# A change to a kernel

A Trainium2 kernel in raw Bass. Each change is traced through the code before it is run; then its result is given, and at the end why.

## The inputs

From the reference program:

~~~python
kernel_name = 'mk_recurrent_d2_jaxref_r8_86a2d3'
~~~

The reference program's inputs, by name, type and shape:

~~~text
L0_attn_x: float32 [8, 512, 128]
L0_attn_ln_w: float32 [4, 128]
L0_attn_ln_b: float32 [4, 128]
L0_attn_log_dt: float32 [4, 128]
L0_attn_A_re_log: float32 [4, 128, 32]
L0_attn_A_im: float32 [4, 128, 32]
L0_attn_C_re: float32 [4, 128, 32]
L0_attn_C_im: float32 [4, 128, 32]
L0_attn_D_skip: float32 [4, 128]
L0_attn_W_out: float32 [4, 256, 128]
L0_attn_b_out: float32 [4, 256]
L0_ffn_weight_fp8: float32 [128, 128]
L0_ffn_bias: float32 [128]
L0_ffn_input_scale: float32 [1]
L0_ffn_weight_scale: float32 [1]
L1_attn_time_decay: float32 [128, 1]
L1_attn_time_first: float32 [128, 1]
L1_attn_time_mix: float32 [1, 1, 128]
L1_attn_Wk: float32 [128, 128]
L1_attn_Wv: float32 [128, 128]
L1_attn_Wr: float32 [128, 128]
L1_attn_Wo: float32 [128, 128]
L1_ffn_gate_w: float32 [8, 128]
L1_ffn_shared_gate: float32 [256, 128]
L1_ffn_shared_up: float32 [256, 128]
L1_ffn_shared_down: float32 [128, 256]
L1_ffn_r_gate: float32 [8, 256, 128]
L1_ffn_r_up: float32 [8, 256, 128]
L1_ffn_r_down: float32 [8, 128, 256]
~~~

## The kernel

This version passes the check below. Parts that the changes do not touch are left out, as marked.

~~~python
from contextlib import ExitStack
import numpy as np
import concourse.bass as bass
from concourse import mybir
P = 128
ARENA = 30656
B, T, H = 8, 512, 128
C = T // P
NL, NM = 4, 32
NSMALL, NBIG = 32, 16
NPOW = NSMALL + NBIG
QH = 16
NQ = H // QH
# ... lines 14 to 19 stand in the diff
LN2_HI = 0.693145751953125
LN2_LO = float(np.log(2) - 0.693145751953125)
# ... lines 22 to 25 left out
AX = mybir.AxisListType.X
F32, BF16, I32, U32 = mybir.dt.float32, mybir.dt.bfloat16, mybir.dt.int32, mybir.dt.uint32
def ds(i, n=1):
    return bass.ds(i, n)
def build(nc, d):
    with ExitStack() as ctx:
        def sb(name, shape, dt=F32):
            return ctx.enter_context(nc.sbuf_tensor(name, shape, dt))
        def pb(name, shape):
            return ctx.enter_context(nc.psum_tensor(name, shape, F32))
        def sem(name):
            return ctx.enter_context(nc.semaphore(name))
        const = sb("const", [P, CW])
        ident = sb("ident", [P, P])
        spectra = sb("spectra", [P, NL, C, NK, H])
# ... lines 41 to 51 left out
        routed = sb("routed", [P, E * (2 * F + 2 * H)])
# ... lines 53 to 59 left out
        strict = const[:, 12 * P + T:12 * P + T + P]
        class Carve:
            def __init__(self, at):
                self.at = at
            def __call__(self, *shape):
                n = int(np.prod(shape))
                v = arena[:, self.at:self.at + n]
                self.at += n
                assert self.at <= ARENA
                if len(shape) == 1:
                    return v
                names = [chr(97 + i) for i in range(len(shape))]
                return v.rearrange(f"p ({' '.join(names)}) -> p {' '.join(names)}",
                                   **dict(zip(names, shape)))
        cut = Carve(0)
# ... lines 75 to 87 left out
        iota = cut(NPOW)
# ... lines 89 to 100 left out
        cut = Carve(0)
# ... lines 102 to 117 left out
        idle = sb("idle", [P, 4])
        assert cut.at <= kgen_end
        tmps, at = [None], 0
        for dist in range(1, C):
            n = (C - dist) * H
            tmps.append(tmp[:, at:at + NK * n].rearrange("p (k n) -> p k n", k=NK))
# ... lines 124 to 142 stand in the diff
        ek = cut(T)
        kv = cut(T)
# ... lines 145 to 150 left out
        tr = cut(T)
        tg = cut(T)
# ... lines 153 to 193 stand in the diff
        wts_in = sem("wts_in")
        x_in_s = sem("x_in_s")
        exps_ready = sem("exps_ready")
        iota_ready = sem("iota_ready")
# ... lines 198 to 235 left out
        glu_tanh = sem("glu_tanh")
# ... lines 237 to 243 stand in the diff
        small_w = sem("small_w")
# ... lines 245 to 249 left out
        xT_ready = sem("xT_ready")
        xm_step = sem("xm_step")
        kvr_psum = sem("kvr_psum")
        kmin_ready = sem("kmin_ready")
# ... lines 254 to 260 stand in the diff
        gu_psum = sem("gu_psum")
# ... lines 262 to 268 left out
        down_psum = sem("down_psum")
# ... lines 270 to 281 stand in the diff
        sil_ready = sem("sil_ready")
        hr_ready = sem("hr_ready")
        hr_turned = sem("hr_turned")
# ... lines 285 to 298 stand in the diff
            u = q % 2
            eng.wait_ge(v_ready, 2 * (q + 1))
            if q >= 2:
                eng.wait_ge(taps_psum, q - 1)
            for l in range(NL):
                rows = slice(NM * l, NM * (l + 1))
                if e is nc.scalar:
                    e.copy(vbd[rows, u, :, l, :], v[rows, u, :, :]).then_inc(done, 1)
# ... lines 307 to 312 left out
        def run_steps(eng, step, rstd0=None):
# ... lines 314 to 326 left out
        def run_batches(eng, batch):
            batch(0, 0)
            batch(1, 1)
            with eng.Fori(1, B // 2 - 1) as i:
                for u in range(2):
                    batch(2 * i + u, u)
            batch(B - 2, 0)
            batch(B - 1, 1)
# ... lines 335 to 347 stand in the diff
            return not isinstance(n, int) or n >= v
        @block.sync
        def _(sp):
            sp.dma_start(raw[:, 1:5, :], d["modes"]).then_inc(modes_in, 16)
            for l in range(NL):
                sp.dma_start(raw[NM * l:NM * (l + 1), 0, :],
                             d["log_dt"][l:l + 1, :].partition_broadcast(NM)).then_inc(modes_in, 16)
            sp.dma_start(const[:, :], d["const"]).then_inc(const_in, 16)
            sp.dma_start(ident[:, :], d["ident"]).then_inc(const_in, 16)
            sp.dma_start(ln_w_rows[:, :, :], d["ln_w"].partition_broadcast(P)).then_inc(rows_in, 16)
            sp.dma_start(d_row, d["d_skip"]).then_inc(rows_in, 16)
            sp.dma_start(cols[:, :], d["cols"]).then_inc(rows_in, 16)
            sp.dma_start(x_in, d["x"]).then_inc(x_in_s, 16)
            sp.dma_start(w_glu[:, :, :], d["w_glu"]).then_inc(wts_in, 16)
            sp.dma_start(biases_raw, d["biases"].partition_broadcast(3)).then_inc(wts_in, 16)
            sp.dma_start(w8[:, :], d["w8"]).then_inc(wts_in, 16)
            sp.dma_start(w_attn[:, :, :], d["w_attn"]).then_inc(wts_in, 16)
            sp.dma_start(w_gate[:, :], d["w_gate"]).then_inc(wts_in, 16)
            sp.dma_start(w_sgu[:, :, :], d["w_sgu"]).then_inc(wts_in, 16)
# ... lines 367 to 387 stand in the diff
            sp.wait_ge(out_s, 16 * B)
        @block.gpsimd
        def _(pool):
            pool.iota(iota[:, 0:NSMALL], pattern=[[1, NSMALL]], base=0, channel_multiplier=0,
# ... lines 392 to 410 stand in the diff
                for j, (lo, n) in enumerate(((0, NSMALL), (NSMALL, NBIG))):
                    pool.tensor_tensor(decay[:, cs, lo:lo + n],
                                       small[:, 1 + j, cs].unsqueeze(2).broadcast_to([P, H // 2, n]),
                                       iota[:, lo:lo + n].unsqueeze(1).broadcast_to([P, H // 2, n]),
# ... lines 415 to 470 left out
            def step(k, first, last):
                if not last:
                    rstd(lstats, lrstd, k + 2, k_par(k))
                if not first:
                    n = k - 2
                    pool.wait_ge(glu_ready, n + 1)
                    hb = h[:, ds(n % B), :, :].squeeze(1) if not isinstance(n, int) else h[:, n % B, :, :]
                    pool.tensor_tensor(hb, hb, prod[:, k_par(k), :, :], ALU.add).then_inc(h_ready, 1)
                if last and k < NL * B:
                    first_residual(k - (NL * B - 2))
                if last and 0 <= k - (NL * B - 1) < 2:
                    rstd(nstats, nrstd, k - (NL * B - 1), (k - (NL * B - 1)) % 2)
            run_steps(pool, step, rstd0=lambda n: rstd(lstats, lrstd, n, n % 2))
            def scaled(n, u):
                pool.wait_ge(mx_tanh, n + 1)
                pool.tensor_tensor(sc[:, u, 1, :], sc[:, u, 0, :], pconst[:, 5, :], ALU.mult).then_inc(sc_ready, 1)
# ... lines 487 to 495 stand in the diff
                    rstd(nstats, nrstd, n + 2, u)
                if follows(n, 1):
# ... lines 498 to 522 stand in the diff
            act.activation(dcol[:, 0:1], cols[:, 5:6], ACT.Exp).then_inc(dcols, 1)
            act.activation(dcol[:, 2:3], cols[:, 6:7], ACT.Exp).then_inc(dcols, 1)
            act.wait_ge(dcols, 1)
            act.activation(dcol[:, 1:2], dcol[:, 0:1], ACT.Exp, scale=-1.0).then_inc(dcols, 1)
            act.wait_ge(decay_ready, 1)
            act.activation(small[:, 9, :], small[:, 3, :], ACT.Sin, scale=TWO_PI).then_inc(small_sin, 1)
            act.activation(small[:, 10, :], small[:, 3, :], ACT.Sin, scale=TWO_PI / 2).then_inc(small_sin, 1)
# ... lines 530 to 599 left out
            def step(k, first, last):
                u = k_par(k)
                if not last or k + 1 < NL * B:
                    make_zn(k + 1, 1 - u)
                if not (isinstance(k, int) and (k < 1 or k > NL * B)):
                    n = k - 1
                    act.wait_ge(y_psum, n + 1)
                    if not (isinstance(n, int) and n < 2):
                        act.wait_ge(glu_psum, n - 1)
                    act.activation(y[:, 1 - u, :], ybank[1 - u][:, :], ACT.Gelu_apprx_tanh).then_inc(y_ready, 1)
                if not first:
                    n = k - 2
                    act.wait_ge(glu_psum, n + 1)
                    if not (isinstance(n, int) and n < 2):
                        act.wait_ge(glu_ready, n - 1)
                    act.activation(th[:, u, :, :],
                                   glbank[:, :, :].rearrange("p a (c o) -> p (a c) o", c=2)[:, :, H:2 * H],
                                   ACT.Tanh, scale=0.5).then_inc(glu_tanh, 1)
            run_steps(act, step)
# ... lines 619 to 632 stand in the diff
                    .then_inc(fo_ready, 1)
                act.wait_ge(attn_psum, n + 1)
                nc.scalar.copy(sa[:, ds(n), :, :].squeeze(1), ybank[1][:, :].rearrange("p (c h) -> p c h", c=C))\
# ... lines 636 to 641 left out
            def second(n, u):
# ... lines 643 to 649 left out
                def gate_tanh(f):
# ... lines 651 to 653 left out
                    act.activation(tg, glbank[:, 0, :], ACT.Tanh, scale=0.5).then_inc(tg_ready, 1)
# ... lines 655 to 659 left out
                if follows(n, 2):
                    norm1(n + 2, u)
                gate_tanh(1)
                if follows(n, 2):
# ... lines 664 to 690 stand in the diff
            for q in range(NQ):
                u = q % 2
                bank = (zbank if u == 0 else glbank)[0:NSMALL, 0:2, :]\
# ... lines 694 to 699 left out
                for c in range(QH):
                    pe.matmul(bank[:, c, :], pow_re[:, u, c, 0:NSMALL], vbd_re[:, u, c, :, :],
                              start=True, stop=False)
                    mm = pe.matmul(bank[:, c, :], pow_im[:, u, c, 0:NSMALL], vbd_im[:, u, c, :, :],
# ... lines 704 to 745 left out
            def step(k, first, last):
# ... lines 747 to 754 left out
                if not (isinstance(k, int) and (k < 1 or k > NL * B)):
# ... lines 756 to 762 left out
                    for c in range(C):
                        for m in range(NK):
                            mm = pe.matmul(ybank[1 - u][:, c * P:(c + 1) * P], acc[:, 1 - u, m, c * H:(c + 1) * H],
                                           inv[:, m, :], start=False, stop=(c == C - 1 and m == NK - 1))
                    mm.then_inc(y_psum, 1)
                if not first:
# ... lines 769 to 776 left out
                    for a in range(2):
                        pe.matmul(glbank[:, a, :], ones3[:, :], bg, start=True, stop=False)
                        for c in range(2):
                            mm = pe.matmul(glbank[:, a, c * 2 * H:(c + 1) * 2 * H],
                                           y[:, u, (2 * a + c) * P:(2 * a + c + 1) * P], wg,
                                           start=False, stop=(c == 1))
                    mm.then_inc(glu_psum, 1)
            run_steps(pe, step)
# ... lines 785 to 791 stand in the diff
            def logits(n, u):
                pe.wait_ge(xT_ready, n + 1)
                for c in range(C):
                    mm = pe.matmul(ybank[0][:, c * E:(c + 1) * E], xT[:, u, c * P:(c + 1) * P], w_gate[:, :],
                                   start=True, stop=True)
                mm.then_inc(logit_psum, 1)
            def kvr(n):
# ... lines 799 to 802 left out
                for m in range(3):
                    mm = pe.matmul(zbank[:, m, :], w_attn[:, m, :], xm, start=True, stop=True)
                mm.then_inc(kvr_psum, 1)
            def outputs(n, u):
# ... lines 807 to 809 left out
                for c in range(C):
                    for f in range(2):
                        mm = pe.matmul(xbank[:, c * H:(c + 1) * H], hs[:, u, f, c * P:(c + 1) * P], w_sd[:, f, :],
                                       start=(f == 0), stop=(f == 1))
                mm.then_inc(down_psum, 1)
                pe.wait_ge(rw_ready, n + 1)
                if at_least(n, 1):
                    pe.wait_ge(sa_ready, n)
                for c in range(C):
# ... lines 819 to 828 stand in the diff
                    if f or at_least(n, 1):
                        pe.wait_ge(ffn_step, 2 * (2 * n + f))
                    for m in range(2):
                        mm = pe.matmul(glbank[:, m, :], w_sgu[:, m, f * P:(f + 1) * P], xT[:, u, :],
                                       start=True, stop=True)
                    mm.then_inc(gu_psum, 1)
                gate_up(0)
                if follows(n, 1):
# ... lines 837 to 842 stand in the diff
                if follows(n, 2):
# ... lines 844 to 893 stand in the diff
            links = [0]
            def link(ins):
                links[0] += 1
                ins.then_inc(dve_chain, 1)
                dve.wait_ge(dve_chain, links[0])
            def tt(o, a, b, op):
                link(dve.tensor_tensor(o, a, b, op))
            def ts(o, a, s1, s2, op0, op1=None):
                link(dve.tensor_scalar(o, a, s1, s2, op0) if op1 is None
                     else dve.tensor_scalar(o, a, s1, s2, op0, op1))
            def stt(o, a, s, b, op0, op1):
                link(dve.scalar_tensor_tensor(out=o, in0=a, scalar=s, in1=b, op0=op0, op1=op1))
# ... lines 906 to 1124 left out
            link(dve.memset(s_num[:, 0:1], 0.0))
            link(dve.memset(s_den[:, 0:1], 0.0))
            def mix(n, u):
                dve.wait_ge(xT_ready, n + 1)
                dve.tensor_scalar(xm, xT[:, u, :], cols[:, 4:5], None, ALU.mult).then_inc(xm_step, 1)
# ... lines 1130 to 1171 stand in the diff
                dve.scalar_tensor_tensor(out=den, in0=ek, scalar=dcol[:, 2:3], in1=s_den[:, 0:T], op0=ALU.mult,
                                         op1=ALU.add).then_inc(wkv_step, 1)
                dve.wait_ge(wkv_step, w + 3)
                dve.scalar_tensor_tensor(out=num, in0=kv, scalar=dcol[:, 2:3], in1=s_num[:, 0:T], op0=ALU.mult,
# ... lines 1176 to 1257 stand in the diff
def constants():
# ... lines 1259 to 1315 left out
~~~

## The check

Each version is built for the chip and then run in the instruction-level simulator with its race detector on. The run must end, and the outputs must be finite and agree with the reference within bounds. A version can fail by a data race, a semaphore race, a deadlock, NaN or inf, wrong values, a read of memory that it has not written, or a refusal by the build. The simulator fills memory that was never written with NaN and refuses most reads of bytes that still belong to an earlier tile. The race detector takes semaphore waits and drains, with what follows from them, as order. Queue order serves between TensorE's matmuls and transposes, except in the row-tile case below; on another engine it does not order a compute instruction's write after an earlier compute instruction's read, whatever the distance. It also counts as data races, when nothing orders them, two engines on one PSUM bank and 32-partition quadrant, reads included; two matmuls from different row tiles of one tiling mode into one bank and quadrant; and two Pool instructions in which different Q7 cores both read or both write the same 16 partitions, the cores being counted from each operand's start partition. A wait on an engine's compute instruction covers its earlier compute instructions. Most reads of SBUF or PSUM bytes last written under another tensor's name are refused, padding included.

## Change 1, to the kernel above

~~~diff
--- before.py
+++ after.py
@@ -14,6 +14,8 @@
 NK = 3
 E, F = 8, 256
 NT = 40
+REGION = B * T + P
+XROW = H + 1
 FMAX8 = 448.0
 EPS = 1e-5
 TWO_PI = 6.283185
@@ -124,19 +126,16 @@
             at += NK * n
         stats = sb("stats", [P, 2, C, 6])
         rs = sb("rs", [P, 2, 8, C])
-        pconst = sb("pconst", [P, 6, C])
+        pconst = sb("pconst", [P, 7, C])
         x1 = x_again
         sa = g0
         fo = h
-        xs = spectra[:, :, :, :, :].rearrange("p a b c d -> p (a b c d)")[:, 0:B * T]\
-            .rearrange("p (b c h) -> p b c h", b=B, c=C)
-        l8_flat = spectra[:, :, :, :, :].rearrange("p a b c d -> p (a b c d)")[:, B * T:B * T + B * C * E]
-        l8 = l8_flat.rearrange("p (b c e) -> p b c e", b=B, c=C)
         cut = Carve(q8_at)
         sg = cut(T)
         xn1 = cut(2, C, H)
         xT = cut(2, T)
         xm = cut(T)
+        xs = cut(2, C, XROW)
         moe_at = cut.at
         cut = Carve(3 * B * T)
         kmin = cut(T)
@@ -153,41 +152,49 @@
         sl = cut(T)
         hs = cut(2, 2, T)
         assert cut.at <= q8_at
-        rt = Carve(3 * B * T)(6, B * C * E)
+        tile_tmp = Carve(3 * B * T)(2, NT, E)
         cut = Carve(moe_at)
         sil = cut(2, F)
         h_r = cut(2, F)
         xt_r = cut(2, P)
         hT_r = cut(2, 2 * P)
-        xtok = cut(2, P)
-        ytok = cut(2, P)
-        cut3 = Carve(3 * B * T)
-        gat = cut3(2, C, H)
-        tot = cut3(2, C, H)
-        oh16 = sb("oh16", [P, B * C * E], BF16)
+        xtok = cut(4, XROW)
+        ytok = cut(4, P)
+        gat = Carve(3 * B * T)(B, C, H)
+        assert 4 * B * T <= moe_at
+        lt = sb("lt", [P, C, E])
+        pick = sb("pick", [P, C, E])
+        oh16 = sb("oh16", [P, C * E], BF16)
+        cum16 = sb("cum16", [P, E], BF16)
+        count = sb("count", [P, E])
+        place = sb("place", [P, C, E])
+        region = sb("region", [P, E])
+        id_f = sb("id_f", [P, B * C])
+        ids = sb("ids", [P, 8], U32)
+        blank = sb("blank", [P, XROW])
         strict16 = sb("strict16", [P, P], BF16)
         ones16 = sb("ones16", [P, P], BF16)
         etab = sb("etab", [P, 6, E])
-        mx = sb("mx", [P, B, C])
-        emin = sb("emin", [P, B * C])
+        mx = sb("mx", [P, 2, C])
+        emin = sb("emin", [P, C])
         sc = sb("sc", [P, 2, 2, C])
-        slot_f = sb("slot_f", [P, B * C])
-        slot = sb("slot", [P, B * C], U32)
-        tile_f = rt[:, 5, :].rearrange("p (t e) -> p t e", e=E)
+        slot_f = sb("slot_f", [P, C])
+        slot = sb("slot", [P, 2, C], U32)
         tile_n = sb("tile_n", [P, NT])
+        tile_s = sb("tile_s", [P, NT])
         tile_e = sb("tile_e", [P, NT], I32)
+        tile_row = sb("tile_row", [P, NT], I32)
+        blank_row = sb("blank_row", [P, E], I32)
         iota_e = sb("iota_e", [P, E])
         iota_t = sb("iota_t", [P, NT])
         ones_e = sb("ones_e", [P, E])
-        run_mask = sb("run_mask", [P, E, B * C])
-        zero_tile = sb("zero_tile", [P, H])
         dcol = sb("dcol", [P, 4])
         zbank = pb("zbank", [P, NK, T])
         glbank = pb("glbank", [P, 2, T])
         ybank = [pb("ybank0", [P, T]), pb("ybank1", [P, T])]
         xbank = pb("xbank", [P, T])
-        x_sorted = nc.dram_tensor("x_sorted", [NT * P, H], F32).ap()
-        y_sorted = nc.dram_tensor("y_sorted", [NT * P, H], F32).ap()
+        x_sorted = nc.dram_tensor("x_sorted", [E * REGION + P, XROW], F32).ap()
+        y_routed = nc.dram_tensor("y_routed", [B * T + P, H], F32).ap()
         modes_in = sem("modes_in")
         const_in = sem("const_in")
         rows_in = sem("rows_in")
@@ -237,7 +244,7 @@
         glu_ready = sem("glu_ready")
         h_ready = sem("h_ready")
         zero_ready = sem("zero_ready")
-        zeros_out = sem("zeros_out")
+        blanks_out = sem("blanks_out")
         routed_in = sem("routed_in")
         x_again_in = sem("x_again_in")
         out_s = sem("out_s")
@@ -254,7 +261,7 @@
         ek_ready = sem("ek_ready")
         tr_ready = sem("tr_ready")
         logit_psum = sem("logit_psum")
-        logit_step = sem("logit_step")
+        place_step = sem("place_step")
         mx_tanh = sem("mx_tanh")
         sc_ready = sem("sc_ready")
         xs_ready = sem("xs_ready")
@@ -270,12 +277,13 @@
         fo_ready = sem("fo_ready")
         w_half = sem("w_half")
         route_step = sem("route_step")
-        oh_ready = sem("oh_ready")
+        masks_ready = sem("masks_ready")
         rank_psum = sem("rank_psum")
-        slot_ready = sem("slot_ready")
+        tables_ready = sem("tables_ready")
         pool_consts = sem("pool_consts")
-        scattered = sem("scattered")
-        tiles_in = [sem(f"tiles_in_{u}") for u in range(2)]
+        scattered = [sem(f"scattered_{u}") for u in range(2)]
+        tiles_in = [sem(f"tiles_in_{u}") for u in range(4)]
+        ids_ready = sem("ids_ready")
         tile_turned = sem("tile_turned")
         tile_copied = sem("tile_copied")
         gur_psum = sem("gur_psum")
@@ -285,14 +293,15 @@
         hT_ready = sem("hT_ready")
         y_r_psum = sem("y_r_psum")
         ytok_ready = sem("ytok_ready")
-        stored = [sem(f"stored_{u}") for u in range(2)]
-        gathered = [sem(f"gathered_{u}") for u in range(2)]
+        stored = [sem(f"stored_{u}") for u in range(4)]
+        routed_back = [sem(f"routed_back_{b}") for b in range(B)]
         tot_ready = sem("tot_ready")
         tot_silu = sem("tot_silu")
         final_step = sem("final_step")
         dcols = sem("dcols")
         RSTD = 11
         WKV = 7
+        PLACE = 12
         CONV = 7
         block = ctx.enter_context(nc.Block())
         def vbd_copies(eng, e, q, v, vbd, done):
@@ -335,13 +344,15 @@
         def follows(n, ahead):
             return not isinstance(n, int) or n + ahead < B
         def run_tiles(eng, step):
-            for k in range(6):
-                step(k, k % 2)
-            with eng.Fori(3, NT // 2) as i:
-                for u in range(2):
-                    step(2 * i + u, u)
-            for k in range(NT, NT + 4):
-                step(k, k % 2)
+            def at(k, u, rounds):
+                step(k, u, lambda back: rounds * 2 + (u - back) // 4)
+            for k in range(8):
+                at(k, k, 0)
+            with eng.Fori(1, NT // 8) as i:
+                for u in range(8):
+                    at(8 * i + u, u, i)
+            for k in range(NT, NT + 6):
+                at(k, k - NT, NT // 8)
         def live(k, back):
             return not isinstance(k, int) or 0 <= k - back < NT
         def at_least(n, v):
@@ -367,21 +378,30 @@
             sp.dma_start(w_sd[:, :, :], d["w_sd"]).then_inc(wts_in, 16)
             sp.wait_ge(kgen_idle, 1)
             sp.dma_start(x_again, d["x"]).then_inc(x_again_in, 16)
-            sp.wait_ge(pool_consts, 6)
-            sp.dma_start(x_sorted.rearrange("(t p) h -> p t h", p=P),
-                         zero_tile[:, :].unsqueeze(1).broadcast_to([P, NT, H])).then_inc(zeros_out, 16)
+            sp.wait_ge(pool_consts, 7)
+            sp.dma_start(x_sorted[E * REGION:, :], blank[:, :]).then_inc(blanks_out, 16)
             sp.wait_ge(g0_ready, B)
             sp.dma_start(routed[:, :], d["w_routed"]).then_inc(routed_in, 16)
-            sp.wait_ge(scattered, 16 * B * C)
-            def load(i, u, past):
-                if past:
-                    sp.wait_ge(tile_turned, i - 1)
-                sp.dma_start(xtok[:, u, :], x_sorted[ds(i * P, P), :]).then_inc(tiles_in[u], 16)
+            sp.wait_ge(tables_ready, 3)
+            for e in range(E):
+                row = sp.value_load(blank_row[0:1, e:e + 1], min_val=0, max_val=E * REGION - P)
+                sp.dma_start(x_sorted[ds(row, P), :], blank[:, :]).then_inc(blanks_out, 16)
+            sp.wait_ge(blanks_out, 16 * (E + 1))
             for u in range(2):
-                load(u, u, False)
-            with sp.Fori(1, NT // 2) as i:
-                for u in range(2):
-                    load(2 * i + u, u, True)
+                sp.wait_ge(scattered[u], 16 * C * B // 2)
+            def load(k, u, quarter):
+                if live(k, 0):
+                    row = sp.value_load(tile_row[0:1, ds(k)], min_val=0, max_val=E * REGION)
+                    if at_least(k, 4):
+                        sp.wait_ge(tile_turned, k - 3)
+                        sp.wait_ge(ids_ready, k - 3)
+                    sp.dma_start(xtok[:, u % 4, :], x_sorted[ds(row, P), :]).then_inc(tiles_in[u % 4], 16)
+            run_tiles(sp, load)
+            for u in range(4):
+                sp.wait_ge(stored[u], 16 * NT // 4)
+            for b in range(B):
+                sp.dma_start(gat[:, b, :, :], y_routed[b * T:(b + 1) * T, :].rearrange("(c p) h -> p c h", p=P))\
+                    .then_inc(routed_back[b], 16)
             for b in range(B):
                 sp.wait_ge(final_step, 3 * (b + 1))
                 sp.dma_start(d["out"][:, b, :, :], x1[:, b, :, :]).then_inc(out_s, 16)
@@ -392,19 +412,23 @@
                       allow_small_or_imprecise_dtypes=True).then_inc(iota_ready, 1)
             pool.iota(iota[:, NSMALL:NPOW], pattern=[[1, NBIG]], base=0, channel_multiplier=0,
                       allow_small_or_imprecise_dtypes=True).then_inc(iota_ready, 1)
-            for m, value in enumerate((-0.5, H / 4, H * EPS, H ** 0.5, -0.5 * H ** 0.5, 0.5)):
+            for m, value in enumerate((-0.5, H / 4, H * EPS, H ** 0.5, -0.5 * H ** 0.5, 0.5, 1.0)):
                 pool.memset(pconst[:, m, :], value).then_inc(iota_ready, 1)
             pool.memset(vbd_re, 0.0).then_inc(iota_ready, 1)
-            pool.memset(zero_tile[:, :], 0.0).then_inc(pool_consts, 1)
+            pool.memset(blank[:, 0:H], 0.0).then_inc(pool_consts, 1)
+            pool.iota(blank[:, H:XROW], pattern=[[1, 1]], base=B * T, channel_multiplier=1,
+                      allow_small_or_imprecise_dtypes=True).then_inc(pool_consts, 1)
+            pool.iota(id_f[:, :], pattern=[[P, B * C]], base=0, channel_multiplier=1,
+                      allow_small_or_imprecise_dtypes=True).then_inc(pool_consts, 1)
+            pool.iota(region[:, :], pattern=[[REGION, E]], base=0, channel_multiplier=0,
+                      allow_small_or_imprecise_dtypes=True).then_inc(pool_consts, 1)
             pool.iota(iota_e[:, :], pattern=[[1, E]], base=0, channel_multiplier=0,
                       allow_small_or_imprecise_dtypes=True).then_inc(pool_consts, 1)
             pool.iota(iota_t[:, :], pattern=[[1, NT]], base=0, channel_multiplier=0,
                       allow_small_or_imprecise_dtypes=True).then_inc(pool_consts, 1)
             pool.memset(ones_e[:, :], 1.0).then_inc(pool_consts, 1)
-            pool.memset(run_mask[:, :, 1:], 1.0).then_inc(pool_consts, 1)
-            pool.memset(run_mask[:, :, 0:1], 0.0).then_inc(pool_consts, 1)
             pool.memset(ones3[:, :], 1.0).then_inc(iota_ready, 1)
-            pool.wait_ge(iota_ready, 10)
+            pool.wait_ge(iota_ready, 11)
             pool.wait_ge(decay_ready, 1)
             for half in range(2):
                 cs = slice(half * H // 2, (half + 1) * H // 2)
@@ -487,9 +511,20 @@
                 pool.wait_ge(sc_ready, 2 * n + 1)
                 pool.tensor_tensor(sc[:, u, 1, :], sc[:, u, 1, :], pconst[:, 5, :], ALU.add).then_inc(sc_ready, 1)
                 pool.wait_ge(sc_ready, 2 * n + 2)
-                pool.tensor_tensor(xs[:, ds(n), :, :].squeeze(1), xn1[:, u, :, :],
+                if at_least(n, 2):
+                    pool.wait_ge(scattered[u], 16 * C * (n // 2))
+                    pool.wait_ge(xs_ready, 2 * (n - 1))
+                pool.tensor_tensor(xs[:, u, :, 0:H], xn1[:, u, :, :],
                                    sc[:, u, 1, :].unsqueeze(2).broadcast_to([P, C, H]), ALU.mult).then_inc(xs_ready, 1)
+                pool.tensor_tensor(xs[:, u, :, H], id_f[:, ds(n * C, C)], pconst[:, 6, :], ALU.mult).then_inc(xs_ready, 1)
+            def scatter(n, u):
+                pool.wait_ge(place_step, PLACE * (n + 1))
+                pool.wait_ge(xs_ready, 2 * (n + 1))
+                for c in range(C):
+                    pool.indirect_dma_start(x_sorted, bass.IndirectOffsetOnAxis(ap=slot[:, u, c:c + 1], axis=0),
+                                            xs[:, u, c, :], None).then_inc(scattered[u], 16)
             scaled(0, 0)
+            scatter(0, 0)
             def second(n, u):
                 if follows(n, 2):
                     first_residual(n + 2)
@@ -498,25 +533,17 @@
                     scaled(n + 1, 1 - u)
                 pool.wait_ge(wkv_step, WKV * (n + 1))
                 pool.tensor_tensor(ratio, num, den, ALU.mult).then_inc(ratio_ready, 1)
+                if follows(n, 1):
+                    scatter(n + 1, 1 - u)
             run_batches(pool, second)
-            pool.wait_ge(slot_ready, 1)
-            pool.wait_ge(xs_ready, B)
-            pool.wait_ge(zeros_out, 16)
-            for b in range(B):
-                for c in range(C):
-                    j = b * C + c
-                    pool.indirect_dma_start(x_sorted, bass.IndirectOffsetOnAxis(ap=slot[:, j:j + 1], axis=0),
-                                            xs[:, b, c, :], None).then_inc(scattered, 16)
-            for u in range(2):
-                pool.wait_ge(stored[u], 16 * NT // 2)
-            for b in range(B):
-                if b >= 2:
-                    pool.wait_ge(tot_ready, b - 1)
-                for c in range(C):
-                    j = b * C + c
-                    pool.indirect_dma_start(gat[:, b % 2, c, :], None, y_sorted,
-                                            bass.IndirectOffsetOnAxis(ap=slot[:, j:j + 1], axis=0))\
-                        .then_inc(gathered[b % 2], 16)
+            def step(k, u, quarter):
+                if live(k, 5):
+                    pool.wait_ge(ytok_ready, k - 4)
+                    pool.wait_ge(ids_ready, k - 4)
+                    v = u - 5
+                    pool.indirect_dma_start(y_routed, bass.IndirectOffsetOnAxis(ap=ids[:, v % 8:v % 8 + 1], axis=0),
+                                            ytok[:, v % 4, :], None).then_inc(stored[v % 4], 16)
+            run_tiles(pool, step)
         @block.scalar
         def _(act):
             act.wait_ge(rows_in, 48)
@@ -619,14 +646,14 @@
             def norm1(n, u):
                 act.wait_ge(nrstd, RSTD * (n + 1))
                 if at_least(n, 2):
-                    act.wait_ge(xs_ready, n - 1)
+                    act.wait_ge(xs_ready, 2 * (n - 1))
                 normalize(xn1[:, u, :, :], x1[:, ds(n), :, :].squeeze(1), u, (xn1_ready, xn1_ready))
             def take_turned(n, u):
                 act.wait_ge(xn1_turned, n + 1)
                 nc.scalar.copy(xT[:, u, :], ybank[0][:, :]).then_inc(xT_ready, 1)
             def best_tanh(n, u):
-                act.wait_ge(logit_step, 2 * (n + 1))
-                act.activation(sc[:, u, 0, :], mx[:, ds(n), :].squeeze(1), ACT.Tanh, scale=0.5).then_inc(mx_tanh, 1)
+                act.wait_ge(place_step, PLACE * n + 2)
+                act.activation(sc[:, u, 0, :], mx[:, u, :], ACT.Tanh, scale=0.5).then_inc(mx_tanh, 1)
             def take_outputs(n):
                 act.wait_ge(down_psum, n + 1)
                 nc.scalar.copy(fo[:, ds(n), :, :].squeeze(1), xbank[:, :].rearrange("p (c h) -> p c h", c=C))\
@@ -664,27 +691,23 @@
                     take_turned(n + 2, u)
             run_batches(act, second)
             take_outputs(B - 1)
-            def step(k, u):
+            def step(k, u, quarter):
                 if live(k, 1):
                     n = k - 1
                     act.wait_ge(gur_psum, n + 1)
                     if at_least(n, 2):
                         act.wait_ge(hr_ready, n - 1)
-                    act.activation(sil[:, 1 - u, :], glbank[:, 1 - u, 0:F], ACT.Silu).then_inc(sil_ready, 1)
-                if live(k, 3):
-                    n = k - 3
-                    act.wait_ge(y_r_psum, n + 1)
-                    if at_least(n, 2):
-                        act.wait_ge(stored[1 - u], 16 * (n // 2))
-                    nc.scalar.copy(ytok[:, 1 - u, :], (xbank[:, 0:P] if u else zbank[:, 2, 0:P])).then_inc(ytok_ready, 1)
+                    act.activation(sil[:, (u - 1) % 2, :], glbank[:, (u - 1) % 2, 0:F], ACT.Silu).then_inc(sil_ready, 1)
                 if live(k, 4):
                     n = k - 4
-                    act.wait_ge(ytok_ready, n + 1)
-                    act.dma_start(y_sorted[ds(n * P, P), :], ytok[:, u, :]).then_inc(stored[u], 16)
+                    act.wait_ge(y_r_psum, n + 1)
+                    if at_least(n, 4):
+                        act.wait_ge(stored[u % 4], 16 * quarter(4))
+                    nc.scalar.copy(ytok[:, u % 4, :], (xbank[:, 0:P] if u % 2 else zbank[:, 2, 0:P])).then_inc(ytok_ready, 1)
             run_tiles(act, step)
             for b in range(B):
                 act.wait_ge(tot_ready, b + 1)
-                act.activation(tot[:, b % 2, :, :], tot[:, b % 2, :, :], ACT.Silu).then_inc(tot_silu, 1)
+                act.activation(gat[:, b, :, :], gat[:, b, :, :], ACT.Silu).then_inc(tot_silu, 1)
         @block.tensor
         def _(pe):
             pe.wait_ge(const_in, 32)
@@ -785,7 +808,7 @@
             def turn(n, u):
                 pe.wait_ge(xn1_ready, C * (n + 1))
                 if at_least(n, 1):
-                    pe.wait_ge(logit_step, 2 * n - 1)
+                    pe.wait_ge(place_step, PLACE * n - 4)
                 for c in range(C):
                     mm = pe.transpose(ybank[0][:, c * P:(c + 1) * P], xn1[:, u, c, :], ident[:, :])
                 mm.then_inc(xn1_turned, 1)
@@ -819,10 +842,20 @@
                     mm = pe.matmul(ybank[1][:, c * H:(c + 1) * H], rw[:, u, c * P:(c + 1) * P], w_attn[:, 3, :],
                                    start=True, stop=True)
                 mm.then_inc(attn_psum, 1)
+            def ranks(n):
+                pe.wait_ge(place_step, PLACE * n + 6)
+                rank = ybank[0][:, C * E:2 * C * E]
+                pe.matmul(rank, strict16[:, :], oh16[:, :], start=True, stop=False)
+                for c in range(1, C):
+                    pe.matmul(rank[:, c * E:], ones16[:, :], oh16[:, 0:(C - c) * E], start=False, stop=False)
+                pe.matmul(rank, ones16[:, :], cum16[:, :].unsqueeze(1).broadcast_to([P, C, E]),
+                          start=False, stop=True).then_inc(rank_psum, 1)
             turn(0, 0)
             pe.wait_ge(w_half, 2)
             logits(0, 0)
             kvr(0)
+            pe.wait_ge(masks_ready, 3)
+            ranks(0)
             turn(1, 1)
             def second(n, u):
                 def gate_up(f):
@@ -837,6 +870,8 @@
                     logits(n + 1, 1 - u)
                 if at_least(n, 1):
                     outputs(n - 1, 1 - u)
+                if follows(n, 1):
+                    ranks(n + 1)
                 gate_up(1)
                 if follows(n, 1):
                     kvr(n + 1)
@@ -844,50 +879,47 @@
                     turn(n + 2, u)
             run_batches(pe, second)
             outputs(B - 1, 1)
-            pe.wait_ge(oh_ready, 3)
-            pe.wait_ge(xT_ready, B)
-            pe.matmul(ybank[0][:, 0:B * C * E], strict16[:, :], oh16[:, :], start=True, stop=True)
-            pe.matmul(ybank[0][:, B * C * E:2 * B * C * E], ones16[:, :], oh16[:, :],
-                      start=True, stop=True).then_inc(rank_psum, 1)
-            pe.wait_ge(slot_ready, 2)
+            pe.wait_ge(place_step, PLACE * B)
+            pe.matmul(ybank[0][:, 0:E], ones16[:, :], cum16[:, :], start=True, stop=True).then_inc(rank_psum, 1)
+            pe.wait_ge(tables_ready, 3)
             pe.wait_ge(routed_in, 16)
             pe.wait_ge(fo_ready, B)
             pe.wait_ge(sa_ready, B)
-            def step(k, u):
+            def step(k, u, quarter):
                 def expert(n):
                     return pe.value_load(tile_e[0:1, ds(n)], min_val=0, max_val=E - 1)
                 e_up = expert(k - 1) if live(k, 1) else None
-                e_down = expert(k - 3) if live(k, 3) else None
+                e_down = expert(k - 4) if live(k, 4) else None
                 if live(k, 0):
-                    pe.wait_ge(tiles_in[u], 16 * (k // 2 + 1))
+                    pe.wait_ge(tiles_in[u % 4], 16 * (quarter(0) + 1))
                     if at_least(k, 2):
                         pe.wait_ge(tile_copied, k - 1)
-                    pe.transpose(zbank[:, u, 0:P], xtok[:, u, :], ident[:, :]).then_inc(tile_turned, 1)
-                if live(k, 1):
-                    n, e = k - 1, e_up
-                    pe.wait_ge(tile_copied, n + 1)
+                    pe.transpose(zbank[:, u % 2, 0:P], xtok[:, u % 4, 0:H], ident[:, :]).then_inc(tile_turned, 1)
+                if live(k, 4):
+                    n, e = k - 4, e_down
+                    pe.wait_ge(hT_ready, n + 1)
                     if at_least(n, 2):
-                        pe.wait_ge(hr_ready, n - 1)
-                    pe.matmul(glbank[:, 1 - u, :], xt_r[:, 1 - u, :], routed[:, ds(e * (2 * F), 2 * F)],
-                              start=True, stop=True).then_inc(gur_psum, 1)
-                if live(k, 2):
-                    n = k - 2
+                        pe.wait_ge(ytok_ready, n - 1)
+                    out = xbank[:, 0:P] if u % 2 else zbank[:, 2, 0:P]
+                    for f in range(2):
+                        mm = pe.matmul(out, hT_r[:, u % 2, f * P:(f + 1) * P],
+                                       routed[:, ds(e * (2 * H) + E * 2 * F + f * H, H)], start=(f == 0), stop=(f == 1))
+                    mm.then_inc(y_r_psum, 1)
+                if live(k, 3):
+                    n, v = k - 3, (u - 3) % 2
                     pe.wait_ge(hr_ready, n + 1)
                     if at_least(n, 2):
                         pe.wait_ge(hT_ready, n - 1)
                     for f in range(2):
-                        mm = pe.transpose(ybank[u][:, f * P:(f + 1) * P], h_r[:, u, f * P:(f + 1) * P], ident[:, :])
+                        mm = pe.transpose(ybank[v][:, f * P:(f + 1) * P], h_r[:, v, f * P:(f + 1) * P], ident[:, :])
                     mm.then_inc(hr_turned, 1)
-                if live(k, 3):
-                    n, e = k - 3, e_down
-                    pe.wait_ge(hT_ready, n + 1)
+                if live(k, 1):
+                    n, v, e = k - 1, (u - 1) % 2, e_up
+                    pe.wait_ge(tile_copied, n + 1)
                     if at_least(n, 2):
-                        pe.wait_ge(ytok_ready, n - 1)
-                    out = xbank[:, 0:P] if u else zbank[:, 2, 0:P]
-                    for f in range(2):
-                        mm = pe.matmul(out, hT_r[:, 1 - u, f * P:(f + 1) * P],
-                                       routed[:, ds(e * (2 * H) + E * 2 * F + f * H, H)], start=(f == 0), stop=(f == 1))
-                    mm.then_inc(y_r_psum, 1)
+                        pe.wait_ge(hr_ready, n - 1)
+                    pe.matmul(glbank[:, v, :], xt_r[:, v, :], routed[:, ds(e * (2 * F), 2 * F)],
+                              start=True, stop=True).then_inc(gur_psum, 1)
             run_tiles(pe, step)
         @block.vector
         def _(dve):
@@ -1130,42 +1162,97 @@
                 dve.wait_ge(xm_step, 2 * n + 1)
                 dve.scalar_tensor_tensor(out=xm[:, 1:T], in0=xT[:, u, 0:T - 1], scalar=dcol[:, 3:4],
                                          in1=xm[:, 1:T], op0=ALU.mult, op1=ALU.add).then_inc(xm_step, 1)
-            def best_logits(n):
+            def place_tokens(n, u):
+                w = PLACE * n
+                cE = [P, C, E]
+                l8 = ybank[0][:, 0:C * E].rearrange("p (c e) -> p c e", c=C)
+                rank = ybank[0][:, C * E:2 * C * E].rearrange("p (c e) -> p c e", c=C)
+                oh = oh16[:, :].rearrange("p (c e) -> p c e", c=C)
                 dve.wait_ge(logit_psum, n + 1)
-                l8n = l8[:, ds(n), :, :].squeeze(1)
-                dve.tensor_copy(l8n, ybank[0][:, 0:C * E].rearrange("p (c e) -> p c e", c=C)).then_inc(logit_step, 1)
-                dve.wait_ge(logit_step, 2 * n + 1)
-                dve.tensor_reduce(mx[:, ds(n), :].squeeze(1), l8n, AX, ALU.max).then_inc(logit_step, 1)
+                dve.tensor_copy(lt[:, :, :], l8).then_inc(place_step, 1)
+                yield
+                dve.wait_ge(place_step, w + 1)
+                dve.tensor_reduce(mx[:, u, :], lt[:, :, :], AX, ALU.max).then_inc(place_step, 1)
+                yield
+                dve.wait_ge(place_step, w + 2)
+                dve.tensor_tensor(pick[:, :, :], lt[:, :, :], mx[:, u, :].unsqueeze(2).broadcast_to(cE),
+                                  ALU.is_ge).then_inc(place_step, 1)
+                yield
+                dve.wait_ge(place_step, w + 3)
+                dve.scalar_tensor_tensor(out=pick[:, :, :], in0=pick[:, :, :], scalar=-float(E),
+                                         in1=iota_e[:, :].unsqueeze(1).broadcast_to(cE),
+                                         op0=ALU.mult, op1=ALU.add).then_inc(place_step, 1)
+                yield
+                dve.wait_ge(place_step, w + 4)
+                dve.tensor_reduce(emin[:, :], pick[:, :, :], AX, ALU.min).then_inc(place_step, 1)
+                yield
+                dve.wait_ge(place_step, w + 5)
+                dve.tensor_tensor(oh, pick[:, :, :], emin[:, :].unsqueeze(2).broadcast_to(cE),
+                                  ALU.is_equal).then_inc(place_step, 1)
+                yield
+                dve.wait_ge(place_step, w + 6)
+                dve.tensor_reduce(count[:, :], oh.rearrange("p c e -> p e c"), AX, ALU.add).then_inc(place_step, 1)
+                yield
+                dve.wait_ge(rank_psum, n + 1)
+                dve.wait_ge(place_step, w + 7)
+                dve.tensor_tensor(place[:, :, :], rank, region[:, :].unsqueeze(1).broadcast_to(cE),
+                                  ALU.add).then_inc(place_step, 1)
+                yield
+                dve.tensor_tensor(cum16[:, :], cum16[:, :], count[:, :], ALU.add).then_inc(place_step, 1)
+                yield
+                dve.wait_ge(place_step, w + 8)
+                dve.tensor_tensor(place[:, :, :], place[:, :, :], oh, ALU.mult).then_inc(place_step, 1)
+                yield
+                dve.wait_ge(place_step, w + 10)
+                dve.tensor_reduce(slot_f[:, :], place[:, :, :], AX, ALU.add).then_inc(place_step, 1)
+                yield
+                dve.wait_ge(place_step, w + 11)
+                if at_least(n, 2):
+                    dve.wait_ge(scattered[u], 16 * C * (n // 2))
+                dve.tensor_copy(slot[:, u, :], slot_f[:, :]).then_inc(place_step, 1)
+                yield
+            dve.memset(cum16[:, :], 0.0).then_inc(masks_ready, 1)
+            dve.tensor_copy(strict16[:, :], strict).then_inc(masks_ready, 1)
+            dve.memset(ones16[:, :], 1.0).then_inc(masks_ready, 1)
+            dve.wait_ge(pool_consts, 7)
             mix(0, 0)
-            best_logits(0)
+            dve.wait_ge(masks_ready, 3)
+            for _ in place_tokens(0, 0):
+                pass
             def second(n, u):
+                routing = place_tokens(n + 1, 1 - u) if follows(n, 1) else iter(())
                 dve.wait_ge(kvr_psum, n + 1)
                 if at_least(n, 1):
                     dve.wait_ge(ek_ready, n)
                 dve.tensor_scalar(kmin, zbank[:, 0, :], 60.0, None, ALU.min).then_inc(kmin_ready, 1)
                 if follows(n, 1):
                     mix(n + 1, 1 - u)
+                next(routing, None)
                 if follows(n, 2):
                     dve.wait_ge(x1_step, 2 * (n + 3))
                     norm_stats(x1[:, ds(n + 2), :, :].squeeze(1), u, nstats)
-                if follows(n, 1):
-                    best_logits(n + 1)
+                next(routing, None)
                 w = WKV * n
                 if at_least(n, 1):
                     dve.wait_ge(wkv_step, w)
                 dve.wait_ge(ek_ready, n + 1)
                 dve.tensor_tensor(kv, ek, zbank[:, 1, :], ALU.mult).then_inc(wkv_step, 1)
+                next(routing, None)
                 step_decay = dcol[:, 1:2].broadcast_to([P, T])
                 dve.tensor_tensor_scan(s_den[:, 1:T + 1], step_decay, ek, 0.0, ALU.mult, ALU.add).then_inc(wkv_step, 1)
+                next(routing, None)
                 dve.wait_ge(wkv_step, w + 1)
                 dve.tensor_tensor_scan(s_num[:, 1:T + 1], step_decay, kv, 0.0, ALU.mult, ALU.add).then_inc(wkv_step, 1)
+                next(routing, None)
                 def shared(f):
                     dve.wait_ge(tg_ready, 2 * n + f + 1)
                     dve.scalar_tensor_tensor(out=sl, in0=tg, scalar=1.0, in1=glbank[:, 0, :], op0=ALU.add,
                                              op1=ALU.mult).then_inc(ffn_step, 1)
+                    next(routing, None)
                     dve.wait_ge(ffn_step, 2 * (2 * n + f) + 1)
                     dve.tensor_tensor(hs[:, u, f, :], sl, glbank[:, 1, :], ALU.mult).then_inc(ffn_step, 1)
                 shared(0)
+                next(routing, None)
                 if at_least(n, 1):
                     dve.wait_ge(ratio_ready, n)
                 dve.wait_ge(wkv_step, w + 2)
@@ -1176,82 +1263,68 @@
                                          op1=ALU.add).then_inc(wkv_step, 1)
                 dve.wait_ge(wkv_step, w + 4)
                 dve.tensor_scalar(den, den, 1e-9, None, ALU.add).then_inc(wkv_step, 1)
+                next(routing, None)
+                next(routing, None)
                 dve.wait_ge(wkv_step, w + 6)
                 dve.reciprocal(den, den).then_inc(wkv_step, 1)
+                next(routing, None)
                 shared(1)
+                for _ in routing:
+                    pass
                 dve.wait_ge(ratio_ready, n + 1)
                 dve.wait_ge(tr_ready, n + 1)
                 dve.scalar_tensor_tensor(out=rw[:, u, :], in0=tr, scalar=1.0, in1=ratio, op0=ALU.add,
                                          op1=ALU.mult).then_inc(rw_ready, 1)
             run_batches(dve, second)
-            NJ = B * C
-            def je(x):
-                return x.rearrange("p (j e) -> p j e", e=E)
-            def ej(x):
-                return x.rearrange("p (e j) -> p e j", e=E)
-            l8j = je(l8_flat)
-            mxj = mx[:, :, :].rearrange("p b c -> p (b c)").unsqueeze(2).broadcast_to([P, NJ, E])
-            dve.wait_ge(logit_step, 2 * B)
-            dve.wait_ge(pool_consts, 6)
-            tt(je(rt[:, 0, :]), l8j, mxj, ALU.is_ge)
-            stt(je(rt[:, 1, :]), je(rt[:, 0, :]), -float(E), iota_e[:, :].unsqueeze(1).broadcast_to([P, NJ, E]),
-                ALU.mult, ALU.add)
-            link(dve.tensor_reduce(emin[:, :], je(rt[:, 1, :]), AX, ALU.min))
-            oh = rt[:, 0, :]
-            tt(je(oh), je(rt[:, 1, :]), emin[:, :].unsqueeze(2).broadcast_to([P, NJ, E]), ALU.is_equal)
-            dve.tensor_copy(oh16[:, :], oh).then_inc(oh_ready, 1)
-            dve.tensor_copy(strict16[:, :], strict).then_inc(oh_ready, 1)
-            dve.memset(ones16[:, :], 1.0).then_inc(oh_ready, 1)
-            dve.wait_ge(rank_psum, 1)
-            total, until = rt[:, 1, :], rt[:, 2, :]
-            link(dve.tensor_copy(ej(total), je(ybank[0][:, NJ * E:2 * NJ * E]).rearrange("p j e -> p e j")))
-            link(dve.tensor_tensor_scan(until, run_mask[:, :, :].rearrange("p e j -> p (e j)"), total, 0.0,
-                                        ALU.mult, ALU.add))
-            tiles, ends, start = etab[:, 0, :], etab[:, 1, :], etab[:, 2, :]
-            ts(tiles, ej(until)[:, :, NJ - 1], 1.0 / P, 127.0 / P - 0.498, ALU.mult, ALU.add)
+            tiles, ends, start, blank_f, total = [etab[:, i, :] for i in range(5)]
+            dve.wait_ge(rank_psum, B + 1)
+            link(dve.tensor_copy(total, ybank[0][:, 0:E]))
+            tt(blank_f, total, region[:, :], ALU.add)
+            dve.tensor_copy(blank_row[:, :], blank_f).then_inc(tables_ready, 1)
+            ts(tiles, total, 1.0 / P, 127.0 / P - 0.498, ALU.mult, ALU.add)
             ts(tiles, tiles, ROUND, -ROUND, ALU.add, ALU.add)
             link(dve.tensor_tensor_scan(ends, ones_e[:, :], tiles, 0.0, ALU.mult, ALU.add))
-            tt(start, ends, tiles, ALU.subtract)
-            ts(start, start, float(P), None, ALU.mult)
-            before = rt[:, 3, :]
-            tt(before, until, total, ALU.subtract)
-            tt(ej(before), ej(before), start.unsqueeze(2).broadcast_to([P, E, NJ]), ALU.add)
-            tt(je(total), ej(before).rearrange("p e j -> p j e"), je(ybank[0][:, 0:NJ * E]), ALU.add)
-            tt(je(total), je(total), je(oh), ALU.mult)
-            link(dve.tensor_reduce(slot_f[:, :], je(total), AX, ALU.add))
-            dve.tensor_copy(slot[:, :], slot_f[:, :]).then_inc(slot_ready, 1)
-            for lo, hi in ((0, NT // 2), (NT // 2, NT)):
-                tf = tile_f[:, 0:hi - lo, :]
-                tt(tf, iota_t[:, lo:hi].unsqueeze(2).broadcast_to([P, hi - lo, E]),
-                   ends.unsqueeze(1).broadcast_to([P, hi - lo, E]), ALU.is_ge)
-                link(dve.tensor_reduce(tile_n[:, lo:hi], tf, AX, ALU.add))
+            past, their = tile_tmp[:, 0, :, :], tile_tmp[:, 1, :, :]
+            tE = [P, NT, E]
+            tt(past, iota_t[:, :].unsqueeze(2).broadcast_to(tE), ends.unsqueeze(1).broadcast_to(tE), ALU.is_ge)
+            link(dve.tensor_reduce(tile_n[:, :], past, AX, ALU.add))
+            tt(their, past, tiles.unsqueeze(1).broadcast_to(tE), ALU.mult)
+            link(dve.tensor_reduce(tile_s[:, :], their, AX, ALU.add))
+            tt(tile_s[:, :], iota_t[:, :], tile_s[:, :], ALU.subtract)
+            ts(tile_s[:, :], tile_s[:, :], float(P), None, ALU.mult)
+            stt(tile_s[:, :], tile_n[:, :], float(REGION), tile_s[:, :], ALU.mult, ALU.add)
+            ts(tile_s[:, :], tile_s[:, :], float(E * REGION), None, ALU.min)
+            dve.tensor_copy(tile_row[:, :], tile_s[:, :]).then_inc(tables_ready, 1)
             ts(tile_n[:, :], tile_n[:, :], float(E - 1), None, ALU.min)
-            dve.tensor_copy(tile_e[:, :], tile_n[:, :]).then_inc(slot_ready, 1)
-            def step(k, u):
+            dve.tensor_copy(tile_e[:, :], tile_n[:, :]).then_inc(tables_ready, 1)
+            def step(k, u, quarter):
                 if live(k, 0):
                     dve.wait_ge(tile_turned, k + 1)
                     if at_least(k, 2):
                         dve.wait_ge(gur_psum, k - 1)
-                    dve.tensor_copy(xt_r[:, u, :], zbank[:, u, 0:P]).then_inc(tile_copied, 1)
+                    dve.tensor_copy(xt_r[:, u % 2, :], zbank[:, u % 2, 0:P]).then_inc(tile_copied, 1)
+                    if at_least(k, 8):
+                        dve.wait_ge(stored[u % 4], 16 * quarter(4))
+                    dve.tensor_copy(ids[:, u:u + 1], xtok[:, u % 4, H:XROW]).then_inc(ids_ready, 1)
+                if live(k, 3):
+                    n, v = k - 3, (u - 3) % 2
+                    dve.wait_ge(hr_turned, n + 1)
+                    if at_least(n, 2):
+                        dve.wait_ge(y_r_psum, n - 1)
+                    dve.tensor_copy(hT_r[:, v, :], ybank[v][:, 0:2 * P]).then_inc(hT_ready, 1)
                 if live(k, 1):
-                    n = k - 1
+                    n, v = k - 1, (u - 1) % 2
                     dve.wait_ge(sil_ready, n + 1)
                     if at_least(n, 2):
                         dve.wait_ge(hr_turned, n - 1)
-                    dve.tensor_tensor(h_r[:, 1 - u, :], sil[:, 1 - u, :], glbank[:, 1 - u, F:2 * F],
+                    dve.tensor_tensor(h_r[:, v, :], sil[:, v, :], glbank[:, v, F:2 * F],
                                       ALU.mult).then_inc(hr_ready, 1)
-                if live(k, 2):
-                    n = k - 2
-                    dve.wait_ge(hr_turned, n + 1)
-                    if at_least(n, 2):
-                        dve.wait_ge(y_r_psum, n - 1)
-                    dve.tensor_copy(hT_r[:, u, :], ybank[u][:, 0:2 * P]).then_inc(hT_ready, 1)
             run_tiles(dve, step)
             for b in range(B):
-                dve.wait_ge(gathered[b % 2], 16 * C * (b // 2 + 1))
-                dve.tensor_tensor(tot[:, b % 2, :, :], gat[:, b % 2, :, :], fo[:, b, :, :], ALU.add).then_inc(tot_ready, 1)
+                dve.wait_ge(routed_back[b], 16)
+                t = gat[:, b, :, :]
+                dve.tensor_tensor(t, t, fo[:, b, :, :], ALU.add).then_inc(tot_ready, 1)
                 dve.wait_ge(tot_silu, b + 1)
-                t = tot[:, b % 2, :, :]
                 dve.tensor_tensor(t, t, sa[:, b, :, :], ALU.mult).then_inc(final_step, 1)
                 dve.wait_ge(final_step, 3 * b + 1)
                 dve.tensor_tensor(x1[:, b, :, :], x1[:, b, :, :], t, ALU.add).then_inc(final_step, 2)
~~~

### Trace

1. The hunks, in order.
- Constants: `REGION` = 4224, `XROW` = 129.
- Buffers: `pconst` gets 7 rows. `xs`, `xtok`, `ytok`, `gat` and `tile_tmp` are arena views. New SBUF tensors include `lt`, `pick`, `cum16`, `count`, `place`, `ids`, `blank`, `tile_row`, `blank_row`; `slot` is [P,2,C]. DRAM `x_sorted` grows and `y_routed` is new.
- Semaphores: `blanks_out`, `place_step`, `masks_ready`, `tables_ready`, `scattered[2]`, four `tiles_in` and `stored`, `ids_ready`, `routed_back[8]`; `PLACE` = 12.
- `run_tiles`: unroll 8, passes `quarter`.
- Sync: blank fills, tile loads at register rows, `gat` loads.
- Pool: new constants, two `xs` writes, scatter per batch, `ytok` scatter.
- Scalar: recounted waits, `ytok` copy at lag 4, Silu on `gat`.
- Tensor: `turn` wait, `ranks` into `ybank[0][:, 32:64]`, totals matmul, reordered tile stages.
- Vector: generator `place_tokens`, tile tables, `ids` copy, final loop.

2. Constants. `iota_ready` receives 2 + 7 + 1 + 1 = 11 increments, matching `wait_ge(iota_ready, 11)`. `pool_consts` receives 7, and Sync and Vector both wait for 7 before reading `blank`, `region`, `iota_e`. Pool reads `id_f` with no printed Pool wait on `pool_consts`, but `scaled(0,0)` waits `mx_tanh` 1. That needs `place_step` 2, which Vector posts after `dve.wait_ge(pool_consts, 7)`.

3. Vector chain in `place_tokens`, w = 12n. Increments 1 to 7 each wait on their predecessor. Step 8 waits `rank_psum` n+1 and w+7.
- Step 9, the `cum16` update, has no wait of its own. It inherits both waits, so it follows the write of `count` (7) and the `ranks` read of `cum16`.
- Does step 1 of batch n+1 overwrite `lt` unordered after step 3 of batch n? Later waits such as w+11 cover it, and likewise `pick` and `count`.
- `oh` is rewritten at step 6 after w+5 of the new batch, which covers step 10 and the earlier `rank_psum` wait.
- `mx[:, u]` is read by Scalar in `best_tanh(n)`. It is rewritten in batch n+2. Vector does wait `ratio_ready` n+1 in `second(n)`, and Pool issues `scaled(n+1)`, which waits `mx_tanh` n+2, before that product. This orders the rewrite.

4. Interleaving in Vector's `second(n)`. The `next` calls land as follows: step 1 after `mix`, 2 after the stats, 3 after `kv`, 4 and 5 after the scans, 6 inside `shared(0)`, 7 after it, 8 and 9 after the `1e-9` add, 10 after `reciprocal`, 11 inside `shared(1)`, 12 in the drain.
- Is there a cycle with TensorE? `ranks(n+1)` waits for step 6, which follows `tg_ready` 2n+1 from `gate_up(0)`, issued before it.
- `gate_up(1)` waits `ffn_step` 4n+2, posted in `shared(0)` before step 8 blocks on `rank_psum`.
- Step 12 waits `scattered[u]` for the batch two back. Pool issued that scatter two rounds earlier, so the printed waits form no cycle.

5. Bank `ybank[0]`. The Trainium skill, "PSUM — Partial Sum Buffer", states that two engines on one bank and quadrant collide even at disjoint columns.
- `ranks(n)` waits 12n+6, covering the Vector read at step 1. Scalar's `take_turned(n)` is covered by the `xT_ready` wait in `logits(n)`.
- `turn(n)` waits 12n−4 = 12(n−1)+8, the rank read of batch n−1. For n=1 that is 8, for n=7 it is 80.
- The totals matmul waits 96, which also covers the last `cum16` update.
- Accumulation: the first matmul has `start=True` over all 32 columns. The rest add onto written columns: `rank[:, 8:]` with `oh16[:, 0:24]`, then 16 and 8 wide, and last `cum16` broadcast over all 32. The ranks come out as prefix counts.

6. Precision of `cum16`. It counts per partition, at most 4·8 = 32, which bf16 holds exactly. The reduce writes `count` in F32, and the bf16 write is an elementwise `tensor_tensor`. Slots stay below 33920, exact in fp32.

7. `xs` and `slot` reuse. `scaled(n)` waits `scattered[u]` ≥ 64·(n//2): 64 for n=2 and 3, 192 for n=7. These are whole-batch totals. The next scatter on that semaphore waits `place_step` 12(n+1), posted after Vector's identical wait, and follows Pool's own wait in queue.

8. Early scatters against the tail fill. `x_sorted[E * REGION:]` covers rows 33792 and up, while real slots stay below e·4224+4096. The bytes written are disjoint.

9. Per-expert blank fills against the scatters. Sync waits `tables_ready` 3, writes rows `total+region` onward for 128 rows, and only afterwards waits `scattered`.
- Does anything order these fills after the last scatters? `tables_ready` follows Vector's work, whose `scattered` waits stop at 192 of 256 on each semaphore. Batches 6 and 7 can be in flight.
- Do the bytes meet? Scatters to expert e land on rows below region+total, and the fill starts at region+total and ends within the region, since 4096+128 = `REGION`. No row is shared.
- Whether the detector takes an indirect write as covering its whole tensor, the Trainium skill does not say. The four scatters of one batch already overlap in flight on the same destination.

10. Tile loads. A tile reads at most region+128·ceil(total/128) ≤ region+total+127, all scattered or blanked; the waits for `blanks_out` 144 and `scattered` 256 precede it. Unused tiles have `tile_n` = 8 and clamp to 33792.
- `quarter(0)+1`: k=0 gives 1, k=4 gives 2, k=8 gives 3, k=39 gives 8+1+1 = 10.
- Load k waits `tile_turned` and `ids_ready` k−3, the readers of tile k−4.
- Vector's `ids` copy follows `tile_turned` k+1, which follows the `tiles_in` wait.

11. Scatter to `y_routed`. Pool at k handles n = k−5 with `ids` column (u−5)%8 = n%8 and `ytok` slot n%4. The tail k=44 has u=4, giving column 7 and slot 3 for n=39.
- Scalar at n=4 (k=8, u=0, rounds 1) waits 16·(2−1) = 16; at n=39 (k=43, u=3, rounds 5) 16·9 = 144.
- Vector at k=8 waits 16, tile 0's scatter, before rewriting column 0.
- The next increment of `stored[u%4]` needs `ytok_ready` for tile k−4, later than Scalar's wait. Is it also after Vector's wait? For k=8, the scatter of tile 4 needs `y_r_psum` 5, hence `hT_ready` 5, posted in Vector step 7, before Vector's wait in step 8. So the scatter of tile 4 may complete before Vector's `wait_ge(stored[0], 16)`, and the wait on 16 is not ordered before the second increment. Tile 4's scatter is issued only after Scalar saw 16, so the first DMA alone takes the count from 0 to 16 on every schedule. The value cannot be met by mixed increments.

12. Padding rows. Blank rows carry ids 4096+p, so every tile with padding at partition p writes row 4096+p of `y_routed`. At most 32+7 = 39 tiles are real, so tile 39 is all blank, and partly filled or blank tiles precede it.
- Are the scatters of tiles 38 and 39 ordered? Scatter n follows only `stored` of tile n−4 and, through Vector, about tile n−6. Tiles n−1 to n−3 use other semaphores and nothing waits on them.
- The Trainium skill, "DMA: Bandwidth & Descriptors", states that a shared engine or queue does not order two DMAs; only the completion semaphore does.
- With 8 experts over 4096 tokens, tile use is about 32+4 = 36, leaving several fully blank tiles in a row. Even at 39, tile 38 is likely partial. Adjacent scatters therefore write the same rows 4096 to 4223 with no order between them, a write-after-write race on DRAM.

13. Final loop. `gat` loads wait `stored` 160 on all four, and `gat` ends at 16384 under the `moe_at` assert. The carve offsets and arena total are in lines left out.

14. Weighing. Counts and bank waits close, and no cycle appears. The shared padding rows of `y_routed` are written by unordered neighbouring DMAs whenever two padded tiles fall within four of each other, which the tile count makes near certain. The forecast is a data race at the `y_routed` scatter, with a build refusal over arena space as a lesser possibility.

Verdict before the run: it fails with a data race (chance of passing: 22 in 100).

### Result

The version failed with a data race.

~~~text
RaceCondition: Single-core race (core 0)
WRITE(y_routed) without proper synchronization with prior op WRITE(y_routed) that updates stored_1 to 64, but this WRITE only waited on stored_1 >= 48. Both are SDMA packets (numbered per (queue, engine) ring, over the whole run, in the order their producers registered them): prior is packet #45 on SWDGE queue 0 (qPoolDynamic) engine 6; current is packet #48 on SWDGE queue 0 (qPoolDynamic) engine 0: different SDMA engines of one queue, and nothing but a waited semaphore orders packets across engines. Remedy: wait the earlier DMA's semaphore before issuing the later one, or keep every packet of [cut]
Prior Instruction I-1426 :  PL DMACopy out=[dt.float32@y_routed_set:[[128, 4224], [1, 128]]] in=[dt.float32@arena_set+28300:[[30656, 128], [1, 128]], dt.uint32@ids_set+5:[[8, 128], [1, 1]], R[Pool_last_index_1424]] queue=qPoolDynamic mode=Copy oob_is_err=True cce_op=AluOpType.bypass single_packet=False ant_dge_precooked=False  update:S[stored_1]+=16
Current Instruction I-1445 :  PL DMACopy out=[dt.float32@y_routed_set:[[128, 4224], [1, 128]]] in=[dt.float32@arena_set+28172:[[30656, 128], [1, 128]], dt.uint32@ids_set:[[8, 128], [1, 1]], R[Pool_last_index_1443]] queue=qPoolDynamic mode=Copy oob_is_err=True cce_op=AluOpType.bypass single_packet=False ant_dge_precooked=False  update:S[stored_0]+=16
~~~

## Trying a fix

Step 12 found it: `ids` columns 5 and 0, with `stored_1` reaching 64, make these tiles 13 and 16, only 48 being waited. Both pad from row 4096 of `y_routed`. A repair must give each tile its own padding rows, which leaves the scatters overlapped.

~~~diff
--- before.py
+++ after.py
@@ -170,5 +170,5 @@
         place = sb("place", [P, C, E])
         region = sb("region", [P, E])
-        id_f = sb("id_f", [P, B * C])
+        id_f = sb("id_f", [P, B * C + NT])
         ids = sb("ids", [P, 8], U32)
         blank = sb("blank", [P, XROW])
@@ -195,5 +195,5 @@
         xbank = pb("xbank", [P, T])
         x_sorted = nc.dram_tensor("x_sorted", [E * REGION + P, XROW], F32).ap()
-        y_routed = nc.dram_tensor("y_routed", [B * T + P, H], F32).ap()
+        y_routed = nc.dram_tensor("y_routed", [B * T + NT * P, H], F32).ap()
         modes_in = sem("modes_in")
         const_in = sem("const_in")
@@ -417,7 +417,7 @@
             pool.memset(vbd_re, 0.0).then_inc(iota_ready, 1)
             pool.memset(blank[:, 0:H], 0.0).then_inc(pool_consts, 1)
-            pool.iota(blank[:, H:XROW], pattern=[[1, 1]], base=B * T, channel_multiplier=1,
+            pool.iota(blank[:, H:XROW], pattern=[[1, 1]], base=B * T + NT * P, channel_multiplier=1,
                       allow_small_or_imprecise_dtypes=True).then_inc(pool_consts, 1)
-            pool.iota(id_f[:, :], pattern=[[P, B * C]], base=0, channel_multiplier=1,
+            pool.iota(id_f[:, :], pattern=[[P, B * C + NT]], base=0, channel_multiplier=1,
                       allow_small_or_imprecise_dtypes=True).then_inc(pool_consts, 1)
             pool.iota(region[:, :], pattern=[[REGION, E]], base=0, channel_multiplier=0,
@@ -1306,5 +1306,6 @@
                     if at_least(k, 8):
                         dve.wait_ge(stored[u % 4], 16 * quarter(4))
-                    dve.tensor_copy(ids[:, u:u + 1], xtok[:, u % 4, H:XROW]).then_inc(ids_ready, 1)
+                    dve.tensor_tensor(ids[:, u:u + 1], xtok[:, u % 4, H:XROW], id_f[:, ds(k + B * C)],
+                                      ALU.min).then_inc(ids_ready, 1)
                 if live(k, 3):
                     n, v = k - 3, (u - 3) % 2
~~~

Column 32+k of `id_f` holds 4096+128k+p. Real ids stay below 4096 and blank ids start at 9216, so the minimum keeps real ids and gives each padding row of each tile its own destination, at most 9215 of 9216 rows. Semaphore counts are unchanged, and `id_f` grows by 160 bytes per partition. The risks are the minimum's direct U32 output and a later race hidden so far; both look small. Chance of passing: 83 in 100.

The patched version passed the check.

The run confirms that private padding rows satisfy the check and that the minimum may be written straight to `ids`; it was not run on a chip. The patch cures the fault for the check: it adds no order, so the scatters keep their overlap, and costs DRAM, `y_routed` growing from 4224 to 9216 rows, and the 160 bytes per partition of `id_f`. "A repair must give each tile its own padding rows" was too strict: a wait before each scatter for the stores of the three tiles before it would also order the rows, but would give up the overlap. "Both pad from row 4096" rests on the code, since the message names no row.

## Why change 1 failed

The rule comes from the Trainium skill, "DMA: Bandwidth & Descriptors": a shared engine or queue does not order a DMA's write after an earlier DMA's write; a waited completion semaphore does. Before the change each tile was stored to its own rows of `y_sorted`, so unordered stores could not meet.

The `gat` loads read only rows 0 to 4095, so by the code the raced rows cannot reach the output on a chip (not run).

On a chip. Only the checker objects to this; by the code and the pages no harm to the result on a chip follows (not run).

The trace in hindsight. Step 12 decided it, with the right cause, though it stressed the last blank tiles, while the reported pair lies in mid-run.

Two statements in step 12 are false. "padding at partition p writes row 4096+p" holds only for fully blank tiles; a partly filled tile writes row 4096+p−(total mod 128). "through Vector, about tile n−6" should be n−5: Vector's step n+3 waits for tile (n+3)−8 before posting `hT_ready` n+1. Step 14's "within four of each other" should be within three, since scatter n follows the scatter of tile n−4. Step 3's "Increments 1 to 7 each wait on their predecessor" holds for 2 to 7 only; increment 1 waits for `logit_psum`.

"about 32+4 = 36" was a guess about the data. Step 13 rested on left-out carve lines; the version built, which settles the space doubt of step 14. For step 9's doubt, the patched version keeps unordered scatters with disjoint rows and passes, so the detector goes by rows written.

To carry over. When a change scatters tiles by an index column, work out the destination rows of the padding entries too. If two scatters can be in flight with no completion wait between them, their rows must differ, or a wait or an explicit drain must be added.
